# A change to a kernel

A Trainium2 kernel in raw Bass. Each change is traced through the code before it is run; then its result is given, and at the end why.

## The inputs

From the reference program:

~~~python
kernel_name = 'mk_recurrent_d2_jaxref_r4_d43df7'
~~~

The reference program's inputs, by name, type and shape:

~~~text
L0_attn_x: float32 [4, 2048, 256]
L0_attn_Wk: float32 [256, 256]
L0_attn_Wv: float32 [256, 256]
L0_attn_Wr: float32 [256, 256]
L0_attn_Wo: float32 [256, 256]
L0_attn_time_decay: float32 [256]
L0_attn_time_first: float32 [256]
L0_attn_mix_k: float32 [1, 1, 256]
L0_attn_mix_v: float32 [1, 1, 256]
L0_attn_mix_r: float32 [1, 1, 256]
L0_ffn_W1: float32 [256, 1024]
L0_ffn_b1: float32 [1024]
L0_ffn_W2: float32 [1024, 256]
L0_ffn_b2: float32 [256]
L1_attn_W_DQ: float32 [256, 64]
L1_attn_W_UQ: float32 [64, 256]
L1_attn_W_QR: float32 [64, 128]
L1_attn_W_DKV: float32 [256, 64]
L1_attn_W_UK: float32 [64, 256]
L1_attn_W_UV: float32 [64, 256]
L1_attn_W_KR: float32 [256, 8]
L1_attn_W_O: float32 [256, 256]
L1_ffn_W_r: float32 [256, 256]
L1_ffn_W_k: float32 [256, 256]
L1_ffn_W_v: float32 [256, 256]
L1_ffn_mu_r: float32 [256]
L1_ffn_mu_k: float32 [256]
~~~

## The kernel

This version passes the check below. Parts that the changes do not touch are left out, as marked.

~~~python
from contextlib import ExitStack
import numpy as np
import concourse.bass as bass
import concourse.mybir as mybir
F32 = mybir.dt.float32
F16 = mybir.dt.float16
I32 = mybir.dt.int32
ALU = mybir.AluOpType
ACT = mybir.ActivationFunctionType
P = 128
BATCH, SEQ, DIM = 4, 2048, 256
TOKENS = BATCH * SEQ
KT = DIM // P
CH = 512
NCH = TOKENS // CH
CPB = SEQ // CH
TPC = CH // P
INTER = 1024
MT = INTER // P
HEADS, D_H, D_R, LATENT = 16, 16, 8, 64
D_QK = D_H + D_R
GH = 4
GROUPS = HEADS // GH
VW = 32
# ... lines 25 to 37 left out
def layer0(nc, a, x1_d, ident, rows_out, early):
    with ExitStack() as ctx:
        def sb(name, shape, dt=F32):
            return ctx.enter_context(nc.sbuf_tensor(name, shape, dt))
        def sem(name):
            return ctx.enter_context(nc.semaphore(name))
# ... lines 44 to 56 left out
        first = sb("a_first", [P, KT])
# ... lines 58 to 60 left out
        half = sb("a_half", [P, TPC])
        WR, WK, WV, VAL, W1, W2, WO, HID = range(8)
        COLUMNS = HID + 1
# ... lines 64 to 67 left out
        scale = sb("a_scale", [P, COLUMNS])
# ... lines 69 to 107 left out
        ps_a = ctx.enter_context(nc.psum_tensor("a_ps0", [P, 2, CH], F32))
        ps_b = ctx.enter_context(nc.psum_tensor("a_ps1", [P, 2, CH], F32))
        ps_c = ctx.enter_context(nc.psum_tensor("a_ps2", [P, 2, CH], F32))
# ... lines 111 to 130 left out
        stats_done = sem("a_stats_done")
# ... lines 132 to 138 left out
        xn_high = sem("a_xn_high")
# ... lines 140 to 178 left out
        with nc.Block() as block:
# ... lines 180 to 256 left out
            def _(act):
# ... lines 258 to 274 left out
                def xn_of(n, c):
                    s = c % 2
                    if c % CPB == 0:
                        act.wait_ge(consts_set, 2)
                        before = zero_col[:].rearrange("p (h k) o -> p h k o", h=2)
                    else:
                        act.wait_ge(xn_low, n)
                        before = xn_half[:, 1 - s, :, :, CH:CH + 1]
                    act.wait_ge(xt_done, n + 1)
                    nc.scalar.activation(xn_half[:, s, :, :, 0:1], before, ACT.Copy).then_inc(xn_edge, 1)
                    nc.scalar.activation(xn_half[:, s, 0, :, 1:CH + 1], ps_t[:], ACT.Copy, scale=XN_SCALE).then_inc(xn_high, 1)
# ... lines 286 to 294 left out
                def hidden(n, m):
                    act.wait_ge(hid_mm, MT * n + m + 1)
                    act.wait_ge(hid_low, MT * n + m + 1)
                    nc.scalar.activation(hid[:, m % RING, :], ps_a[:, m % 2, :], ACT.Relu, bias=b_1[:, m:m + 1],
                                         scale=hid_scale).then_inc(hid_done, 1)
# ... lines 300 to 332 left out
                for i, (t, column, loaded) in enumerate(((raw_1, W1, ffn_loaded[0]), (raw_2, W2, ffn_loaded[1]), (b_1[:], HID, small_loaded),
                                                         (raw_o, WO, raw_o_loaded))):
                    act.wait_ge(loaded, 16)
# ... lines 336 to 354 left out
                def body(b, c, left):
# ... lines 356 to 360 left out
                    nc.scalar.activation(rwkv_half[:, 0], rwkv[:], ACT.Copy).then_inc(rwkv_high, 1)
# ... lines 362 to 368 left out
            def _(dve):
                for counts_from_one in (bonus_done, rwkv_done, gate_in_done, prod_done):
                    dve.sem_inc(counts_from_one, 1)
                def layernorm(n, c, turn):
                    dve.wait_ge(x_loaded[c % X], 16 * (turn + 1))
                    for j in range(TPC):
                        nc.vector.bn_stats(stats[:, j, :], x[:, c % X, j, :]).then_inc(stats_done, 1)
                def aggregate():
                    for j in range(TPC):
                        nc.vector.bn_aggr(mv[:, j, :], stats[:, j, :]).then_inc(mv_done, 1)
# ... lines 379 to 385 left out
                def xn_low_of(n, c):
                    dve.wait_ge(xn_high, n + 1)
                    nc.vector.scalar_tensor_tensor(xn_half[:, c % 2, 1, :, 1:CH + 1], ps_t[:], XN_SCALE, xn_half[:, c % 2, 0, :, 1:CH + 1],
                                                   ALU.mult, ALU.subtract).then_inc(xn_low, 1)
# ... lines 390 to 424 left out
                def states(n):
                    dve.wait_ge(exp_done, 3 * n + 1)
                    dve.wait_ge(v_done, n + 1)
                    nc.vector.scalar_tensor_tensor(new_v[:], ps_c[:], unscale[:, WV:WV + 1], e_new[:], ALU.mult, ALU.mult).then_inc(new_done, 1)
# ... lines 429 to 439 left out
                    nc.vector.scalar_tensor_tensor(out_num[:], ps_c[:], unscale[:, WV:WV + 1], e_bonus[:], ALU.mult, ALU.mult).then_inc(bonus_done, 1)
# ... lines 441 to 455 left out
                def scales(group, steps):
# ... lines 457 to 459 left out
                    nc.vector.reciprocal(scale[:, group], power[:, group]).then_inc(bound_done, 1)
                    dve.wait_ge(bound_done, steps + 2)
                    nc.vector.tensor_scalar(scale[:, group], scale[:, group], F16_TARGET, None, ALU.mult).then_inc(scale_done, 1)
# ... lines 463 to 465 left out
                dve.wait_ge(stats_done, TPC)
# ... lines 467 to 485 left out
                nc.vector.tensor_scalar(key_scale[:], scale[:, WK:WV], XN_SCALE, None, ALU.mult).then_inc(bound_done, 1)
# ... lines 487 to 489 left out
                dve.wait_ge(stats_done, 2 * TPC)
# ... lines 491 to 509 left out
                nc.vector.tensor_tensor(unscale[:, W1:W2], unscale[:, W1:W2], scale[:, HID:COLUMNS], ALU.mult).then_inc(consts_done, 1)
# ... lines 511 to 516 left out
                dve.wait_ge(stats_done, 3 * TPC)
# ... lines 518 to 523 left out
                def body(b, c, left):
# ... lines 525 to 532 left out
                    if left >= 3:
                        layernorm(n + 3, c + 3, b + (c + 3) // X)
                        dve.wait_ge(stats_done, TPC * (n + 3) + TPC)
# ... lines 536 to 555 left out
            def _(pe):
# ... lines 557 to 577 left out
                def projections(n, c, between=None):
# ... lines 579 to 587 left out
                    project(ps_c, w_v, c).then_inc(v_done, 1)
                def hidden(n, c):
                    for m in range(MT):
# ... lines 591 to 594 left out
                        products(ps_a[:, m % 2, :], [(halves(w_1, k, slice(m * P, (m + 1) * P)),
                                                      [xn_half[:, c % 2, h, k, 1:CH + 1] for h in range(2)])
                                                     for k in range(KT)]).then_inc(hid_mm, 1)
                def ffn(n):
                    pe.wait_ge(dist_done, n + 1)
                    for m in range(MT):
                        pe.wait_ge(hid_low, MT * n + m + 1 + RING)
                        for j in range(TPC):
                            mm = products(ps_ffn[:, j, :], [(halves(hid_half, m, slice(j * P, (j + 1) * P)), halves(w_2, m))],
                                          first=(m == 0 and j % 2 == 0), last=(m == MT - 1 and j % 2 == 1))
# ... lines 605 to 623 left out
                def body(b, c, left):
# ... lines 625 to 636 left out
                    for j in range(TPC):
                        mm = products(ps_out[:, j, :], [(halves(rwkv_half, k, slice(j * P, (j + 1) * P)), halves(w_o, k)) for k in range(KT)])
                    mm.then_inc(out_done, 1)
                    if left >= 1:
                        ffn(n + 1)
                chunks(pe, body)
def scratch(nc):
    def dram(name, shape, dt=F32):
# ... lines 645 to 651 stand in the diff
    }
class RowsOut:
    def __init__(self, ctx, nc):
        self.last = ctx.enter_context(nc.sbuf_tensor("rows_out1", [P, TPC, DIM], F32))
        self.stored = [ctx.enter_context(nc.semaphore(f"rows_stored{i}")) for i in range(2)]
    def add(self, ctx, nc):
        self.slots = (ctx.enter_context(nc.sbuf_tensor("rows_out0", [P, TPC, DIM], F32, side="right")), self.last)
class Scales:
    def __init__(self, ctx, nc):
        self.score = ctx.enter_context(nc.sbuf_tensor("score_scale", [P, 1], F32))
        self.attn = ctx.enter_context(nc.sbuf_tensor("attn_scale", [P, 1], F32))
        self.out = ctx.enter_context(nc.sbuf_tensor("out_unscale", [P, 1], F32))
        self.w_o = ctx.enter_context(nc.sbuf_tensor("w_o_halves", [P, 2, KT, DIM], F16))
class Early:
    def __init__(self, ctx, nc):
        def sb(name, shape):
            return ctx.enter_context(nc.sbuf_tensor(name, shape, F32, side="right"))
        def sem(name):
            return ctx.enter_context(nc.semaphore(name))
        self.x = sb("rows", [P, CPB, TPC, DIM])
# ... lines 672 to 678 left out
        self.raw_kr = sb("b_rawkr", [P, KT, VW + D_R])
# ... lines 680 to 687 left out
    def load_weights(self, sp, a):
        for t, name in self.weights:
            source = a[name]
            if len(t.shape) == 3:
# ... lines 692 to 698 stand in the diff
            return ctx.enter_context(nc.sbuf_tensor(name, shape, dt))
        def sem(name):
            return ctx.enter_context(nc.semaphore(name))
        QW = DIM + 2 * HEADS * D_R
        XS = CPB
# ... lines 704 to 711 left out
        w_c = sb("b_wc", [P, 2, KT, 4 * LATENT], F16)
        w_q = sb("b_wq", [P, 2, QW], F16)
        w_uk = sb("b_wuk", [P, 2, DIM], F16)
        w_kr = sb("b_wkr", [P, 2, KT, VW + D_R], F16)
        w_uv = sb("b_wuv", [P, 2, DIM], F16)
        w_r = sb("b_wr", [P, 2, KT, DIM], F16)
        w_k = sb("b_wk", [P, 2, KT, DIM], F16)
        cos = sb("b_cos", [P, SEQ])
        sin = sb("b_sin", [P, SEQ])
        DQ, DKV, WQ, WUK, WKR, WUV, WR, WK, WO, X, CQ, CKV, Q, K, ATTN = range(15)
# ... lines 722 to 727 left out
        scale = sb("b_scale", [P, ATTN + 1])
# ... lines 729 to 731 left out
        half = sb("b_half", [P, TPC])
# ... lines 733 to 741 left out
        PREVS = 2 * KT + 1
        mix_now = sb("b_mix_now", [P, 2, KT])
        mix_prev = sb("b_mix_prev", [P, 2, KT])
        xn_half = sb("b_xnh", [P, 2, KT, CH], F16)
        x_r, x_k = (sb(f"b_x{n}", [P, KT, CH]) for n in "rk")
        xr_half, xk_half = (sb(f"b_x{n}h", [P, 2, KT, CH], F16) for n in "rk")
        lat = sb("b_lat", [P, 2, CH], F16)
        q_cos = sb("b_qcos", [P, CH])
        q_sin = sb("b_qsin", [P, CH])
        k_cos = sb("b_kcos", [D_R, CH])
        k_sin = sb("b_ksin", [D_R, CH])
        qc = sb("b_qc", [P, 2, 2, KT, CH], F16)
        kc = sb("b_kc", [P, 2, 2, KT, CH], F16)
        qr = sb("b_qr", [P, 2, 2, CH], F16)
        kr = sb("b_kr", [D_R, 2, 2, CH], F16)
        val = sb("b_val", [P, 2, GROUPS, TPC, GH, VW])
        sig_r = sb("b_sigr", [P, TPC, DIM])
        gate = rows_out.slots
        ps_a = ctx.enter_context(nc.psum_tensor("b_ps0", [P, 2, CH], F32))
        ps_b = ctx.enter_context(nc.psum_tensor("b_ps1", [P, 2, CH], F32))
        ps_c = ctx.enter_context(nc.psum_tensor("b_ps2", [P, 2, CH], F32))
        ps_t = ctx.enter_context(nc.psum_tensor("b_ps3", [P, 2, CH], F32))
        ps_val = ps_a[:].rearrange("p a (j d) -> p (a j) d", d=DIM)
        ps_r = ps_b[:].rearrange("p a (j d) -> p (a j) d", d=DIM)
        ps_kv = ps_c[:].rearrange("p a (j d) -> p (a j) d", d=DIM)
        late_loaded = sem("b_late_loaded")
        stored = [sem(f"b_stored{i}") for i in range(2)]
# ... lines 769 to 772 left out
        bound_done = sem("b_bound_done")
# ... lines 774 to 776 left out
        stats_done = sem("b_stats_done")
# ... lines 778 to 781 left out
        prev_done = sem("b_prev_done")
        xn_high = sem("b_xn_high")
        xn_low = sem("b_xn_low")
# ... lines 785 to 796 left out
        kc_mm = sem("b_kc_mm")
# ... lines 798 to 804 left out
        kc_high = sem("b_kc_high")
# ... lines 806 to 811 left out
        qr_sum = sem("b_qr_sum")
        qr_high = sem("b_qr_high")
        qr_low = sem("b_qr_low")
        sig_done = sem("b_sig_done")
        val_done = sem("b_val_done")
        gate_in_done = sem("b_gate_in_done")
        gate_sig_done = sem("b_gate_sig_done")
# ... lines 819 to 826 stand in the diff
        W_C = KT * 2 * LATENT
        normed = ((raw_c[:, :, LEFT], DQ, flat(act_k)[:, 0:W_C].rearrange("p (k n) -> p k n", k=KT)),
                  (raw_c[:, :, RIGHT], DKV, flat(act_k)[:, W_C:2 * W_C].rearrange("p (k n) -> p k n", k=KT)),
                  (raw_uk, WUK, flat(x_k)[:, 0:DIM]), (raw_uv, WUV, flat(x_k)[:, DIM:2 * DIM]),
                  (raw_kr, WKR, x_r[:, :, 0:VW + D_R]), (mixes[:], X, x_r[:, :, P:P + KT]))
# ... lines 832 to 835 left out
        def chunks(eng, body):
            for b in range(BATCH):
                for c in range(CPB):
                    body(b, c, CPB if b < BATCH - 1 else CPB - 1 - c)
# ... lines 840 to 843 left out
        with nc.Block() as block:
            @block.sync
            def _(sp):
                for s in range(2):
                    sp.sem_inc(stored[s], 16)
                for s in range(2):
                    sp.wait_ge(rows_out.stored[s], 16 * NCH // 2 + 16)
                sp.dma_start(x[:, XS - 1], x_v3[XS - 1]).then_inc(x_loaded[XS - 1], 16)
                sp.dma_start(cos[:], a["cos"]).then_inc(late_loaded, 16)
                sp.dma_start(sin[:], a["sin"]).then_inc(late_loaded, 16)
                sp.dma_start(w_v[:], a["W1vT"].rearrange("(k p) n -> p k n", p=P)).then_inc(late_loaded, 16)
# ... lines 855 to 874 stand in the diff
                    sp.wait_ge(gate_done, n + 1 + 1)
                    sp.dma_start(gate_v3[n], gate[s][:]).then_inc(rows_out.stored[s], 16)
                def body(b, c, left):
                    n = count(b, c)
                    if left >= XS:
                        sp.wait_ge(xhat_done, TPC * n + TPC)
                        sp.dma_start(x[:, c], x_v3[n + XS]).then_inc(x_loaded[c], 16)
                    store(b, c)
                    if left == CPB - 1:
                        for s in range(2):
                            sp.wait_ge(stored[s], 16 * STORES * CPB // 2 + 16)
                        for part in range(Operands.LOADS):
                            load_group(sp, d, first, 0, 0, part)
                chunks(sp, body)
                for s in range(2):
                    sp.wait_ge(stored[s], 16 * STORES * NCH // 2 + 16)
            @block.gpsimd
            def _(pool):
                for counts_from_one in (kr_low, gate_done):
                    pool.sem_inc(counts_from_one, 1)
                pool.memset(half[:], -0.5).then_inc(consts_set, 1)
# ... lines 896 to 900 left out
                def rstd_of(n):
# ... lines 902 to 906 left out
                    nc.gpsimd.tensor_tensor(rstd[:], var_eps[:], half[:], ALU.pow).then_inc(rstd_done, 1)
                    pool.wait_ge(rstd_done, 4 * n + 3)
                    nc.gpsimd.tensor_tensor(shift[:], shift[:], rstd[:], ALU.mult).then_inc(rstd_done, 1)
                def xr_low_of(n):
                    pool.wait_ge(xr_high, n + 1)
                    nc.gpsimd.tensor_tensor(xr_half[:, 1], x_r[:], xr_half[:, 0], ALU.subtract).then_inc(xr_low, 1)
# ... lines 913 to 915 left out
                for s in range(2):
                    pool.memset(val[:, s].rearrange("p g j h e -> p (g j h) e")[:, :, D_H:D_H + 1], 1.0).then_inc(consts_set, 1)
                rstd_of(1)
                xr_low_of(0)
                def body(b, c, left):
                    n, s = count(b, c), c % 2
                    pool.wait_ge(kr_parts, 2 * n + 2)
                    nc.gpsimd.tensor_tensor(k_cos[:], k_cos[:], k_sin[:], ALU.add).then_inc(kr_sum, 1)
                    pool.wait_ge(relu_done, n + 1)
                    nc.gpsimd.tensor_tensor(act_k[:], relu[:], relu[:], ALU.mult).then_inc(act_done, 1)
                    pool.wait_ge(qr_parts, 2 * n + 2)
# ... lines 927 to 936 stand in the diff
                        nc.gpsimd.tensor_tensor(gate[s][:], gate_in[:], gate_sig[:], ALU.mult).then_inc(gate_done, 1)
                chunks(pool, body)
            @block.scalar
            def _(act):
# ... lines 941 to 947 left out
                def load(name, source):
                    register = act.alloc_register(name)
                    act.load(register, source[0:1].bitcast(I32))
                    return register
                act.wait_ge(bound_done, 12)
                x_scale = load("b_x_scale", scale[:, X:X + 1])
                def normalise(n, c, first=False):
                    act.wait_ge(rstd_done, 4 * n + 4)
                    if not first:
                        act.wait_ge(xt_done, n)
# ... lines 958 to 964 stand in the diff
                    if c % CPB == 0:
                        act.wait_ge(consts_set, 2)
                        before = zero_col[:]
                    else:
                        act.wait_ge(prev_done, PREVS * n)
                        before = edge[:, :, CH:CH + 1]
                    act.wait_ge(mix_done, 2 * KT * n)
                    nc.scalar.activation(edge[:, :, 0:1], before, ACT.Copy).then_inc(prev_done, 1)
                    act.wait_ge(prev_done, PREVS * n + 1)
                    act.wait_ge(bound_done, 15)
                    for i in (1, 0):
# ... lines 976 to 986 stand in the diff
                    nc.scalar.activation(xr_half[:, 0], x_r[:], ACT.Copy).then_inc(xr_high, 1)
                normalise(0, 0, first=True)
                xn_of(0, 0)
                for w, halves, i in parts:
                    nc.scalar.activation(halves[:, 0], w, ACT.Copy, scale=scale[:, i:i + 1]).then_inc(w_high, 1)
                act.wait_ge(scale_done, 1)
# ... lines 993 to 999 stand in the diff
                        act.wait_ge(lat_mm, 2 * n + i + 1)
                        nc.scalar.activation(lat[:, i], ps_a[:, i, :], ACT.Copy, scale=f).then_inc(lat_high, 1)
                latents_high(0)
                def body(b, c, left):
                    n, s = count(b, c), c % 2
                    act.wait_ge(k_mm, n + 1)
                    nc.scalar.activation(relu[:], ps_b[:], ACT.Relu, scale=mix_k_factor).then_inc(relu_done, 1)
# ... lines 1007 to 1020 stand in the diff
                    act.wait_ge(consts_set, 8)
# ... lines 1022 to 1028 stand in the diff
                    act.wait_ge(gate_in_done, n + 1 + 1)
                    nc.scalar.activation(gate_sig[:], gate_in[:], ACT.Sigmoid).then_inc(gate_sig_done, 1)
                chunks(act, body)
            @block.vector
            def _(dve):
                dve.sem_inc(gate_in_done, 1)
                def layernorm(n, c, turn):
                    dve.wait_ge(x_loaded[c % XS], 16 * (turn + 1))
                    for j in range(TPC):
                        nc.vector.bn_stats(stats[:, j, :], x[:, c % XS, j, :]).then_inc(stats_done, 1)
                def aggregate(n):
                    if n:
                        dve.wait_ge(rstd_done, 4 * n - 2)
                    for j in range(TPC):
                        nc.vector.bn_aggr(mv[:, j, :], stats[:, j, :]).then_inc(mv_done, 1)
                def xn_low_of(n):
# ... lines 1045 to 1051 stand in the diff
                        for k in range(KT):
# ... lines 1053 to 1060 stand in the diff
                layernorm(0, 0, 0)
                dve.wait_ge(stats_done, TPC)
                aggregate(0)
                dve.wait_ge(weights_loaded, 16 * early.loads)
                for t, column, sq in normed:
                    nc.vector.tensor_tensor_reduce(out=sq, in0=t, in1=t, scale=1.0, scalar=0.0, op0=ALU.mult, op1=ALU.add,
# ... lines 1067 to 1084 left out
                nc.vector.reciprocal(scale[:], power[:]).then_inc(bound_done, 1)
                nc.vector.tensor_scalar(inverse[:], power[:], 1.0 / F16_TARGET, None, ALU.mult).then_inc(bound_done, 1)
                dve.wait_ge(bound_done, 11)
                nc.vector.tensor_scalar(scale[:], scale[:], F16_TARGET, None, ALU.mult).then_inc(bound_done, 1)
                dve.wait_ge(bound_done, 12)
                nc.vector.tensor_scalar(mix_prev[:], mixes[:], -1.0, 1.0, ALU.mult, ALU.add).then_inc(bound_done, 1)
                nc.vector.tensor_scalar(mix_now[:], mixes[:], scale[:, X:X + 1], None, ALU.mult).then_inc(bound_done, 1)
                dve.wait_ge(bound_done, 13)
                nc.vector.tensor_scalar(mix_prev[:], mix_prev[:], scale[:, X:X + 1], None, ALU.mult).then_inc(bound_done, 1)
                for weight, operand, result in ((DQ, X, CQ), (DKV, X, CKV), (WQ, CQ, Q), (WUK, CKV, K), (WKR, X, K)):
                    nc.vector.tensor_scalar(factor[:, weight:weight + 1], inverse[:, weight:weight + 1], inverse[:, operand:operand + 1],
                                            scale[:, result:result + 1], ALU.mult, ALU.mult).then_inc(bound_done, 1)
# ... lines 1097 to 1100 left out
                nc.vector.tensor_copy(scales.attn[:], scale[:, ATTN:])
                nc.vector.tensor_scalar(scales.out[:], inverse[:, WO:X], inverse[:, ATTN:], None, ALU.mult)
                layernorm(1, 1, 0)
                dve.wait_ge(stats_done, 2 * TPC)
                dve.wait_ge(scale_done, 1)
                aggregate(1)
                for j, (w, halves, i) in enumerate(parts):
                    dve.wait_ge(w_high, j + 1)
                    nc.vector.scalar_tensor_tensor(halves[:, 1], w, scale[:, i:i + 1], halves[:, 0], ALU.mult, ALU.subtract).then_inc(w_low, 1)
                xn_low_of(0)
                mix(0, 0, first=True)
                xk_low_of(0)
                dve.wait_ge(late_loaded, 48)
                def body(b, c, left):
                    n, s, t = count(b, c), c % 2, slice(c * CH, (c + 1) * CH)
                    low = slice(LATENT, 2 * LATENT)
# ... lines 1117 to 1122 left out
                    for t_k, rows, table in ((k_cos, slice(0, D_R), cos), (k_sin, slice(VW, VW + D_R), sin)):
                        nc.vector.scalar_tensor_tensor(t_k[:], ps_t[rows, 0, :], factor[rows, WKR:WKR + 1], table[rows, t],
                                                       ALU.mult, ALU.mult).then_inc(kr_parts, 1)
                    dve.wait_ge(qc_high, n + 1)
                    nc.vector.scalar_tensor_tensor(qc[:, s, 1], ps_c[:], factor[:, WQ:WQ + 1], qc[:, s, 0],
                                                   ALU.mult, ALU.subtract).then_inc(qc_low, 1)
                    for i, (t_q, table) in enumerate(((q_cos, cos), (q_sin, sin))):
# ... lines 1130 to 1147 stand in the diff
                    nc.vector.tensor_tensor(gate_in[:], ps_kv, sig_r[:], ALU.mult).then_inc(gate_in_done, 1)
                    if left == 0:
                        dve.wait_ge(gate_sig_done, n + 1)
                        dve.wait_ge(rows_out.stored[s], 16 * (NCH // 2 + turns(b, c)) + 16)
# ... lines 1152 to 1154 left out
            def _(pe):
# ... lines 1156 to 1176 left out
                def body(b, c, left):
# ... lines 1178 to 1185 left out
                    for m in range(KT):
                        mm = channels(ps_b[:, m, :], w_k, xk_half, slice(m * P, (m + 1) * P))
                    mm.then_inc(k_mm, 1)
                    channels(ps_t[0:VW + D_R, 0, :], w_kr, xn_half, slice(None)).then_inc(kr_mm, 1)
# ... lines 1190 to 1192 left out
                    for m in range(KT):
                        mm = products(ps_c[:, m, :], [(lambda h: w_q[:, h, m * P:(m + 1) * P], lambda h: lat[:, 0])], both)
# ... lines 1195 to 1203 left out
                    for j in range(TPC):
                        if j == TPC // 2:
                            pe.wait_ge(qc_low, n + 1)
                            for m in range(KT):
                                mm = products(ps_c[:, m, :], [(lambda h: w_uk[:, h, m * P:(m + 1) * P], lambda h: lat[:, 1])], both)
                            mm.then_inc(kc_mm, 1)
# ... lines 1210 to 1224 left out
class Operands:
    VPARTS = 4
    LOADS = 4 * GH + VPARTS
    def __init__(self, ctx, nc, slot):
        self.memory = ctx.enter_context(nc.sbuf_tensor(f"c_qk{slot}", [P, 2, 2, SEQ], F16))
        self.q = self.memory[:, 0]
        self.k = self.memory[:, 1]
        self.v = ctx.enter_context(nc.sbuf_tensor(f"c_v{slot}", [P, KEYT, GH * VW], F32))
# ... lines 1233 to 1240 stand in the diff
        sp.dma_start(into.v[:, tiles], d["v"][b, g, :, tiles]).then_inc(into.loaded, 16)
def channel_view(t):
    return t.rearrange("(k p) (n t) -> n p k t", p=P, t=CH)
def token_view(t):
    return t.rearrange("(n j p) c -> n p j c", j=TPC, p=P)
def attention(nc, d, rows_out, score_scale, first, ahead):
    HALF = CH // 2
    HALVES = SEQ // HALF
    TPH = HALF // P
    LAG = 3
# ... lines 1251 to 1253 left out
    BLOCKS = CH // VW
    PARTS = (slice(0, 1), slice(1, GH))
# ... lines 1256 to 1260 left out
        both = [[(c, kt, 0, CH, 0)] for kt in range(TPH * c + 1)]
        tail = [(c, TPH * c + 1, 0, CH - P, P), (c, TPH * high + 1, CH - P, P, CH - P)]
        units = [TPH * high] + list(range(TPH * (c + 1), TPH * high))
        left = units.pop()
# ... lines 1265 to 1273 left out
    for g in range(BATCH * GROUPS):
# ... lines 1275 to 1279 left out
    STEPS = N // (BATCH * GROUPS)
# ... lines 1281 to 1287 left out
    chunks = BATCH * GROUPS * CPB
# ... lines 1289 to 1303 left out
    with ExitStack() as ctx:
        def sb(name, shape, dt=F32):
            return ctx.enter_context(nc.sbuf_tensor(name, shape, dt))
        def sem(name):
            return ctx.enter_context(nc.semaphore(name))
# ... lines 1309 to 1313 left out
        o_norm, stored = ahead.o_norm, ahead.o_stored
        ps_a = ctx.enter_context(nc.psum_tensor("c_ps_a", [P, 1, CH], F32))
        ps_b = ctx.enter_context(nc.psum_tensor("c_ps_b", [P, 2, GH - 1, CH], F32))
# ... lines 1317 to 1327 left out
        with nc.Block() as block:
            @block.sync
            def _(sp):
                for s in range(OUTS):
                    sp.sem_inc(stored[s], 16 * GH)
                for s in range(2):
                    sp.wait_ge(rows_out.stored[s], 16 * NCH + 16)
                def store(e):
                    b, g, c = e // (GROUPS * CPB), e // CPB % GROUPS, e % CPB
                    sp.wait_ge(ot_done, e + 1)
                    for j in range(GH):
                        head = g * GH + j
                        rows = d["attn"][head * D_H:(head + 1) * D_H, b * SEQ:(b + 1) * SEQ].rearrange("r (n t) -> r n t", t=HALF)
                        sp.dma_start(rows[:, c::HALVES - 1 - 2 * c][:, 0:2],
                                     o_norm[VW * j:VW * j + D_H, e % OUTS, :].rearrange("p (n t) -> p n t", t=HALF)).then_inc(stored[e % OUTS], 16)
                def load_rows(i):
# ... lines 1344 to 1346 left out
                    elif i < NCH * TPC + ahead.X_ROWS * TPC:
                        n, j = (i - NCH * TPC) // TPC, i % TPC
                        sp.dma_start(ahead.x1[:, n, j], token_view(d["x1"])[n, :, j]).then_inc(ahead.loaded[n], 16)
                rows_loaded = 0
                for t in range(N + LAG + 5):
# ... lines 1352 to 1357 left out
                    part = step - LAG - 1
# ... lines 1359 to 1366 left out
                    if group == BATCH * GROUPS - 1 and 0 <= part < ahead.ROWS:
                        if part == 0:
                            for o in range(OUTS):
                                sp.wait_ge(stored[o], 16 * GH * (GROUPS * CPB // OUTS) + 16 * GH)
                        sp.dma_start(ahead.attn[:, part], channel_view(d["attn"])[part]).then_inc(ahead.loaded[part], 16)
                assert rows_loaded >= (NCH + ahead.X_ROWS) * TPC
            @block.scalar
            def _(act):
                unscale = act.alloc_register("c_unscale")
                act.load(unscale, score_scale[0:1, 0:1].bitcast(I32))
                for t in range(N):
# ... lines 1378 to 1380 left out
                    nc.scalar.activation(probs[:, t % NPROB, PARTS[0]], ps_a[:], ACT.Exp, scale=unscale).then_inc(exp_a_done, 1)
                    nc.scalar.activation(probs[:, t % NPROB, PARTS[1]], ps_b[:, t % 2], ACT.Exp, scale=unscale).then_inc(exp_b_done, 1)
            @block.vector
            def _(dve):
# ... lines 1385 to 1387 left out
                def reciprocal(e):
                    dve.wait_ge(tok_done, e + 1)
                    nc.vector.reciprocal(recip[:, e % 2], o_tok[:, e % 2, :, D_H]).then_inc(recip_done, 1)
# ... lines 1391 to 1395 left out
                def to_channels(e):
                    dve.wait_ge(norm_done, e + 1)
                    dve.wait_ge(stored[e % OUTS], 16 * GH * (e // OUTS) + 16 * GH)
                    nc.vector.transpose(o_norm[:, e % OUTS, :], o_tok[:, e % 2].rearrange("p k r -> p (k r)")).then_inc(ot_done, 1)
                def clip(t, part):
                    dve.wait_ge(exp_b_done if part.stop == GH else exp_a_done, t + 1)
# ... lines 1402 to 1433 left out
            def _(pe):
# ... lines 1435 to 1445 left out
                def scores(t):
                    g = group_of[t]
                    q, k = slots[g % 2].q, slots[g % 2].k
                    if t == 0 or group_of[t - 1] != g:
                        pe.wait_ge(slots[g % 2].loaded, 16 * Operands.LOADS * (g // 2 + 1))
# ... lines 1451 to 1454 left out
                    for c, kt, at, w, column in steps[t]:
                        for x, n, tokens in queries(q, c, column, w):
                            for i, (hk, hq) in enumerate(TERMS):
                                for j in range(GH):
                                    rows = slice(VW * j, VW * j + D_QK)
                                    into = ps_b[:, t % 2, j - 1, at + x:at + x + n] if j else ps_a[:, 0, at + x:at + x + n]
# ... lines 1461 to 1487 left out
class Ahead:
# ... lines 1489 to 1492 left out
    def __init__(self, ctx, nc):
        def sb(name, shape):
            return ctx.enter_context(nc.sbuf_tensor(name, shape, F32))
        def sem(name):
            return ctx.enter_context(nc.semaphore(name))
# ... lines 1498 to 1503 left out
        self.loaded = [sem(f"d_loaded{i}") for i in range(self.SLOTS)]
def layer1_output(nc, d, scales, ahead, out):
    with ExitStack() as ctx:
        def sb(name, shape, dt=F32):
            return ctx.enter_context(nc.sbuf_tensor(name, shape, dt))
        def sem(name):
            return ctx.enter_context(nc.semaphore(name))
        SLOTS, ROWS, X_ROWS = ahead.SLOTS, ahead.ROWS, ahead.X_ROWS
        OUT, HALVES, SUMS = 4, 4, 4
        LOADS = 16 * 2
        early_rows = 16 * (TPC - 1)
        w_o, gate, loaded = scales.w_o, ahead.gate, ahead.loaded
# ... lines 1516 to 1520 left out
        stored = [sem(f"d_stored{i}") for i in range(OUT)]
# ... lines 1522 to 1533 left out
        with nc.Block() as block:
            @block.sync
            def _(sp):
                for s in range(X_ROWS, SLOTS):
                    sp.dma_start(x1(s), x1_v[s]).then_inc(loaded[s], 16)
                for s in range(ahead.OUTS):
                    sp.wait_ge(ahead.o_stored[s], batch_stored(SLOTS // CPB))
                for s in range(ROWS, SLOTS):
                    sp.dma_start(attn(s), attn_v[s]).then_inc(loaded[s], 16)
                for s in range(ahead.OUTS):
                    sp.wait_ge(ahead.o_stored[s], batch_stored(BATCH))
                for n in range(NCH):
                    sp.wait_ge(sum_done, n + 1)
                    sp.dma_start(out_v[n], prod[:, n % OUT]).then_inc(stored[n % OUT], 16)
                    if n + SLOTS < NCH:
                        sp.dma_start(attn(n % SLOTS), attn_v[n + SLOTS]).then_inc(loaded[n % SLOTS], 16)
                        sp.dma_start(x1(n % SLOTS), x1_v[n + SLOTS]).then_inc(loaded[n % SLOTS], 16)
                for s in range(OUT):
                    sp.wait_ge(stored[s], 16 * NCH // OUT)
# ... lines 1553 to 1565 left out
            def _(act):
                attn_scale = act.alloc_register("d_attn_scale")
                act.load(attn_scale, scales.attn[0:1, 0:1].bitcast(I32))
                for n in range(NCH):
                    act.wait_ge(loaded[n % SLOTS], LOADS * (n // SLOTS + 1) + (early_rows if n % SLOTS < X_ROWS else 0))
                    if n >= HALVES:
                        act.wait_ge(out_mm, n - HALVES + 1)
                    nc.scalar.activation(attn_t[:, n % HALVES, 0], attn(n % SLOTS), ACT.Copy, scale=attn_scale).then_inc(t_high, 1)
# ... lines 1574 to 1599 left out
def build(nc, a, out):
    d = scratch(nc)
    with ExitStack() as ctx:
# ... lines 1603 to 1609 left out
        first = Operands(ctx, nc, 0)
# ... lines 1611 to 1621 left out
    return (np.ascontiguousarray(np.tile(t, (HEADS, 1)).astype(np.float32)) for t in (cos, sin))
# ... lines 1623 to 1656 left out
~~~

## The check

Each version is built for the chip and then run in the instruction-level simulator with its race detector on. The run must end, and the outputs must be finite and agree with the reference within bounds. A version can fail by a data race, a semaphore race, a deadlock, NaN or inf, wrong values, a read of memory that it has not written, or a refusal by the build. The simulator fills memory that was never written with NaN and refuses most reads of bytes that still belong to an earlier tile.

## Change 1, to the kernel above

~~~diff
--- before.py
+++ after.py
@@ -645,7 +645,10 @@
         return nc.dram_tensor(name, shape, dt, kind="Internal").ap()
     return {
         "x1": dram("x1_d", [TOKENS, DIM]),
-        "qk": dram("qk_d", [BATCH, HEADS, VW, 2, 2, SEQ], F16),
+        "qc": dram("qc_d", [BATCH, 2, DIM, SEQ], F16),
+        "qr": dram("qr_d", [BATCH, 2, HEADS * D_R, SEQ], F16),
+        "kc": dram("kc_d", [BATCH, 2, DIM, SEQ], F16),
+        "kr": dram("kr_d", [BATCH, 2, D_R, SEQ], F16),
         "v": dram("v_d", [BATCH, GROUPS, P, KEYT, GH * VW]),
         "gate": dram("gate_d", [TOKENS, DIM]),
         "attn": dram("attn_d", [DIM, TOKENS]),
@@ -692,7 +695,7 @@
                 source = source.rearrange("(k p) n -> p k n", p=P)
             sp.dma_start(t, source).then_inc(self.weights_loaded, 16)
         sp.dma_start(self.mixes[:], a["mixes1"].rearrange("p (m k) -> p m k", m=2)).then_inc(self.weights_loaded, 16)
-STORES = 13
+STORES = 5
 def layer1_projections(nc, a, d, ident, rows_out, early, scales, first):
     with ExitStack() as ctx:
         def sb(name, shape, dt=F32):
@@ -819,8 +822,6 @@
         gate_done = sem("b_gate_done")
         x_v3 = d["x1"].rearrange("(n j p) c -> n p j c", j=TPC, p=P)
         gate_v3 = d["gate"].rearrange("(n j p) c -> n p j c", j=TPC, p=P)
-        content = d["qk"].rearrange("b (m e) r q h t -> b m e r q h t", m=KT)
-        rotary = d["qk"].rearrange("b e r q h t -> b r e q h t")
         LEFT, RIGHT = slice(0, 2 * LATENT), slice(2 * LATENT, 4 * LATENT)
         def flat(t):
             return t[:].rearrange("p k n -> p (k n)")
@@ -855,20 +856,15 @@
                 def store(b, c):
                     n, s, t = count(b, c), c % 2, slice(c * CH, (c + 1) * CH)
                     sp.wait_ge(qc_low, n + 1)
-                    for h in range(2):
-                        for m in range(KT):
-                            sp.dma_start(content[b, m, :, 0:D_H, 0, h, t], qc[:, s, h, m]).then_inc(stored[s], 16)
+                    sp.dma_start(d["qc"][b, :, :, t].rearrange("h (m p) t -> p (h m) t", p=P),
+                                 qc[:, s].rearrange("p h m t -> p (h m) t")).then_inc(stored[s], 16)
                     sp.wait_ge(kr_low, n + 1 + 1)
-                    for h in range(2):
-                        sp.dma_start(rotary[b, D_H:D_QK, :, 1, h, t],
-                                     kr[:, s, h:h + 1].to_broadcast([D_R, HEADS, CH])).then_inc(stored[s], 16)
+                    sp.dma_start(d["kr"][b, :, :, t].rearrange("h p t -> p h t"), kr[:, s]).then_inc(stored[s], 16)
                     sp.wait_ge(kc_low, n + 1)
-                    for h in range(2):
-                        for m in range(KT):
-                            sp.dma_start(content[b, m, :, 0:D_H, 1, h, t], kc[:, s, h, m]).then_inc(stored[s], 16)
+                    sp.dma_start(d["kc"][b, :, :, t].rearrange("h (m p) t -> p (h m) t", p=P),
+                                 kc[:, s].rearrange("p h m t -> p (h m) t")).then_inc(stored[s], 16)
                     sp.wait_ge(qr_low, n + 1)
-                    for h in range(2):
-                        sp.dma_start(d["qk"][b, :, D_H:D_QK, 0, h, t], qr[:, s, h]).then_inc(stored[s], 16)
+                    sp.dma_start(d["qr"][b, :, :, t].rearrange("h p t -> p h t"), qr[:, s]).then_inc(stored[s], 16)
                     sp.wait_ge(val_done, n + 1 + 1)
                     sp.dma_start(d["v"][b, :, :, c * TPC:(c + 1) * TPC, :].rearrange("g p m e -> p g m e"),
                                  val[:, s].rearrange("p g j h e -> p g j (h e)")).then_inc(stored[s], 16)
@@ -927,10 +923,10 @@
                     nc.gpsimd.tensor_tensor(q_cos[:], q_cos[:], q_sin[:], ALU.add).then_inc(qr_sum, 1)
                     pool.wait_ge(kr_high, n + 1)
                     nc.gpsimd.tensor_tensor(kr[:, s, 1, :], k_cos[:], kr[:, s, 0, :], ALU.subtract).then_inc(kr_low, 1)
+                    if left >= 1:
+                        xr_low_of(n + 1)
                     if left >= 2:
                         rstd_of(n + 2)
-                    if left >= 1:
-                        xr_low_of(n + 1)
                     if left >= 1:
                         pool.wait_ge(gate_sig_done, n + 1)
                         pool.wait_ge(rows_out.stored[s], 16 * (NCH // 2 + turns(b, c)) + 16)
@@ -958,7 +954,7 @@
                     for j in range(TPC):
                         nc.scalar.activation(xhat[:, j, :], x[:, c % XS, j, :], ACT.Identity, bias=shift[:, j:j + 1],
                                              scale=rstd[:, j:j + 1]).then_inc(xhat_done, 1)
-                def xn_of(n, c):
+                def xn_of(n, c, between=None):
                     act.wait_ge(xt_done, n + 1)
                     nc.scalar.activation(xn_half[:, 0], ps_t[:], ACT.Copy, scale=x_scale).then_inc(xn_high, 1)
                     edge = prev[:].rearrange("p i k t -> p (i k) t")
@@ -976,11 +972,14 @@
                         for k in range(KT):
                             nc.scalar.activation(prev[:, i, k, 1:CH + 1], ps_t[:, k, :], ACT.Copy,
                                                  scale=mix_prev[:, i, k:k + 1]).then_inc(prev_done, 1)
-                def mixed_high(n, first=False):
+                        if i and between:
+                            between()
+                def xk_high_of(n, first=False):
                     act.wait_ge(mix_done, 2 * KT * n + KT)
                     if not first:
                         act.wait_ge(k_mm, n)
                     nc.scalar.activation(xk_half[:, 0], x_k[:], ACT.Copy).then_inc(xk_high, 1)
+                def xr_high_of(n, first=False):
                     act.wait_ge(mix_done, 2 * KT * n + 2 * KT)
                     if not first:
                         act.wait_ge(r_mm, n)
@@ -993,7 +992,8 @@
                 c_factor, q_factor, k_factor, v_factor, r_factor, mix_k_factor = (
                     load(f"b_factor{i}", factor[:, i:i + 1]) for i in (DQ, WQ, WUK, WUV, WR, WK))
                 ckv_factor = load("b_factor_ckv", factor[:, DKV:DKV + 1])
-                mixed_high(0, first=True)
+                xk_high_of(0, first=True)
+                xr_high_of(0, first=True)
                 normalise(1, 1)
                 def latents_high(n):
                     for i, f in enumerate((c_factor, ckv_factor)):
@@ -1007,14 +1007,15 @@
                     act.wait_ge(stored[s], 16 * STORES * turns(b, c) + 16)
                     act.wait_ge(qc_mm, n + 1)
                     nc.scalar.activation(qc[:, s, 0], ps_c[:], ACT.Copy, scale=q_factor).then_inc(qc_high, 1)
-                    if left >= 1:
-                        xn_of(n + 1, c + 1)
-                    act.wait_ge(kc_mm, n + 1)
-                    nc.scalar.activation(kc[:, s, 0], ps_c[:], ACT.Copy, scale=k_factor).then_inc(kc_high, 1)
+                    def keys_high():
+                        act.wait_ge(kc_mm, n + 1)
+                        nc.scalar.activation(kc[:, s, 0], ps_c[:], ACT.Copy, scale=k_factor).then_inc(kc_high, 1)
+                    if left >= 1:
+                        xn_of(n + 1, c + 1, keys_high)
+                    else:
+                        keys_high()
                     act.wait_ge(kr_sum, n + 1)
                     nc.scalar.activation(kr[:, s, 0, :], k_cos[:], ACT.Copy).then_inc(kr_high, 1)
-                    act.wait_ge(qr_sum, n + 1)
-                    nc.scalar.activation(qr[:, s, 0, :], q_cos[:], ACT.Copy).then_inc(qr_high, 1)
                     act.wait_ge(r_mm, n + 1)
                     nc.scalar.activation(sig_r[:], ps_r, ACT.Sigmoid, scale=r_factor).then_inc(sig_done, 1)
                     act.wait_ge(val_mm, n + 1)
@@ -1022,7 +1023,11 @@
                     nc.scalar.activation(val[:, s, :, :, :, 0:D_H].rearrange("p g j h e -> p g (j h) e"),
                                          ps_val.rearrange("p j (g h e) -> p g j h e", g=GROUPS, h=GH), ACT.Copy, scale=v_factor).then_inc(val_done, 1)
                     if left >= 1:
-                        mixed_high(n + 1)
+                        xk_high_of(n + 1)
+                    act.wait_ge(qr_sum, n + 1)
+                    nc.scalar.activation(qr[:, s, 0, :], q_cos[:], ACT.Copy).then_inc(qr_high, 1)
+                    if left >= 1:
+                        xr_high_of(n + 1)
                         latents_high(n + 1)
                     if left >= 2:
                         normalise(n + 2, c + 2)
@@ -1045,7 +1050,7 @@
                     dve.wait_ge(xn_high, n + 1)
                     nc.vector.scalar_tensor_tensor(xn_half[:, 1], ps_t[:], scale[:, X:X + 1], xn_half[:, 0],
                                                    ALU.mult, ALU.subtract).then_inc(xn_low, 1)
-                def mix(n, c, between=None, first=False):
+                def mix(n, c, first=False):
                     if not first:
                         dve.wait_ge(xr_low, n)
                     for i, t in ((1, x_k), (0, x_r)):
@@ -1053,8 +1058,6 @@
                             dve.wait_ge(prev_done, PREVS * n + 1 + (KT + k + 1 if i == 0 else k + 1))
                             nc.vector.scalar_tensor_tensor(t[:, k, :], ps_t[:, k, :], mix_now[:, i, k:k + 1],
                                                            prev[:, i, k, 0:CH], ALU.mult, ALU.add).then_inc(mix_done, 1)
-                        if i and between:
-                            between()
                 def xk_low_of(n):
                     dve.wait_ge(xk_high, n + 1)
                     nc.vector.tensor_tensor(xk_half[:, 1], x_k[:], xk_half[:, 0], ALU.subtract).then_inc(xk_low, 1)
@@ -1130,18 +1133,22 @@
                         dve.wait_ge(qr_mm, 2 * n + i + 1)
                         nc.vector.scalar_tensor_tensor(t_q[:], ps_a[:, i, :], factor[:, WQ:WQ + 1], table[:, t],
                                                        ALU.mult, ALU.mult).then_inc(qr_parts, 1)
+                    if left >= 1:
+                        xn_low_of(n + 1)
                     dve.wait_ge(kc_high, n + 1)
                     nc.vector.scalar_tensor_tensor(kc[:, s, 1], ps_c[:], factor[:, WUK:WUK + 1], kc[:, s, 0],
                                                    ALU.mult, ALU.subtract).then_inc(kc_low, 1)
+                    if left >= 1:
+                        mix(n + 1, c + 1)
+                    if left >= 2:
+                        layernorm(n + 2, c + 2, b + (c + 2) // XS)
+                    if left >= 1:
+                        xk_low_of(n + 1)
+                    if left >= 2:
+                        dve.wait_ge(stats_done, TPC * (n + 2) + TPC)
+                        aggregate(n + 2)
                     dve.wait_ge(qr_high, n + 1)
                     nc.vector.tensor_tensor(qr[:, s, 1, :], q_cos[:], qr[:, s, 0, :], ALU.subtract).then_inc(qr_low, 1)
-                    if left >= 2:
-                        layernorm(n + 2, c + 2, b + (c + 2) // XS)
-                        dve.wait_ge(stats_done, TPC * (n + 2) + TPC)
-                    if left >= 1:
-                        xn_low_of(n + 1)
-                        mix(n + 1, c + 1, (lambda: aggregate(n + 2)) if left >= 2 else None)
-                        xk_low_of(n + 1)
                     dve.wait_ge(kv_mm, n + 1)
                     dve.wait_ge(sig_done, n + 1 + 1)
                     dve.wait_ge(gate_done, n + 1)
@@ -1233,8 +1240,15 @@
         self.loaded = ctx.enter_context(nc.semaphore(f"c_loaded{slot}"))
 def load_group(sp, d, into, b, g, part):
     if part < 4 * GH:
-        j, kind, half = part // 4, part // 2 % 2, part % 2
-        sp.dma_start(into.memory[VW * j:VW * j + D_QK, kind, half], d["qk"][b, g * GH + j, 0:D_QK, kind, half]).then_inc(into.loaded, 16)
+        j, name, rotary = part // 4, "qk"[part // 2 % 2], part % 2
+        head, rows = g * GH + j, slice(VW * j + (D_H if rotary else 0), VW * j + (D_QK if rotary else D_H))
+        if not rotary:
+            source = d[name + "c"][b, :, head * D_H:(head + 1) * D_H, :]
+        elif name == "q":
+            source = d["qr"][b, :, head * D_R:(head + 1) * D_R, :]
+        else:
+            source = d["kr"][b]
+        sp.dma_start((into.q if name == "q" else into.k)[rows], source.rearrange("h r t -> r h t")).then_inc(into.loaded, 16)
     else:
         n = KEYT // Operands.VPARTS
         tiles = slice((part - 4 * GH) * n, (part - 4 * GH + 1) * n)
~~~

### Trace

1. Hunks in order.
   - `scratch`: `qk` becomes `qc`, `qr`, `kc`, `kr` (DRAM).
   - `STORES` goes from 13 to 5.
   - The `content` and `rotary` views are removed.
   - `store`: new DMAs on `stored[s]`.
   - Pool: `xr_low_of(n + 1)` now precedes `rstd_of(n + 2)`.
   - ACT: `xn_of` gains `between`; `mixed_high` splits into `xk_high_of` and `xr_high_of`; `keys_high` runs inside `xn_of`; the `qr_high` copy moves behind `xk_high_of(n + 1)`.
   - DVE: `mix` loses `between`; `xn_low_of` moves before `kc_low`; `mix`, `layernorm`, `xk_low_of`, `aggregate` follow, then `qr_low`.
   - `load_group`: reads the four new tensors, still `into.loaded`.

2. Store count. `store` now issues qc, kr, kc, qr and v: 5 DMAs, 80 per chunk, equal to `STORES = 5`. The old count was 4+2+4+2+1 = 13. `stored[s]` starts at 16. A slot serves 2 chunks per batch, so `16 * STORES * CPB // 2 + 16` = 176 stands for batch 0, and the final wait is 16·5·16//2+16 = 656, which is 8 chunks per slot.

3. Can 176 be filled by later stores while an early one is unfinished, as DMA engines finish independently? ACT waits `stored[s] >= 16 * STORES * turns(b, c) + 16` before `qc_high`. Slot 0 at turn 1 needs 96, at turn 2 needs 176. SP's first store of that chunk waits `qc_low`, which waits `qc_high`. So every store of turn 2 is issued after 176 has been reached, and 176 is unambiguous. The Trainium skill's DMA page warns about shared semaphores in flight; this chain supplies the needed full-count wait.

4. Store shapes. `d["qc"][b, :, :, t]` is [2, 256, 512]. In `p (h m) t` the h step is 256·2048 and the m step 128·2048 with m = 2, so the two merge into 4 equal steps. The SBUF side `qc[:, s]` has h step 2·512 and m step 512, merging to 4 also. Both are [128, 4, 512]. kr: [8, 2, 512] on both sides. qr: [128, 2, 512] on both. All are F16, so no cast on the SP queue; partitions come from dim 0 and the last dim is contiguous.

5. Load contents. Parts 0..15 give j = part//4, name by part//2%2, rotary by part%2. Part 0: rows 0..15 from `qc` head rows, [16, 2, 2048], into `into.q[rows]`, also [16, 2, 2048]. Part 1: rows 16..23 from `qr` rows head·8..+8. Part 3: rows 16..23 of k from `kr[b]`, [8, 2, 2048]. Part 15: j = 3, rows 112..119. All 24 rows of each head and both halves are covered, and `LOADS` stays 20. Head mapping: the old `(m e) r` had channel m·128+e·16+r = head·16+r, matching `head * D_H`; rotary was head·8+r, matching `head * D_R`. k's rotary part was broadcast on store and is now shared on load: same values.

6. Who writes the new DRAM before the first load? Batch 0 group 0 is loaded under the 176 waits on both slots; every chunk of batch 0 is then stored. Its reads touch index 0 of each tensor while stores still touch batch 3. The remaining groups are loaded in a later block, after SP's 656 waits.

7. DVE `xn_low_of(n + 1)` before `kc_low`: a cycle? It needs `xn_high` n+2. ACT reaches it after `qc_high`, then `xt_done` n+2. In the old text ACT's `xn_of` stood before `kc_high`, which `kc_low` needs, so transposes cannot have depended on `kc_low(n)`. `kr_parts` and `qr_parts` are still emitted before it. At n=0: ACT copies xn, then writes prev for i=1, and only then waits `kc_mm >= 1`. PE's kc product waits `qc_low >= 1`, emitted before `qr_parts` on DVE. No cycle.

8. Counts through `xn_of(1)`: prev_done is 5 after chunk 0; the edge makes 6, i=1 makes 7 and 8, `kc_high` rises, then i=0 makes 9 and 10. DVE `kc_low` needs only `kc_high`; `mix(1)` waits 5+1+1 = 7, 8, then 9, 10. ACT's own wait `mix_done >= 2 * KT * 1` = 4 is met by chunk 0's mix. These agree. In the last chunk (n=15, left=0), `keys_high()` is called directly and DVE skips the next-chunk work.

9. Could the delayed `qr_high(n)` block? ACT waits mix_done 4(n+1)+2, which DVE supplies after `kc_low`; then qr_sum n+1, which Pool supplies before `kr_low` and `xr_low_of`. Pool's `kr_low` needs `kr_high`, placed before sig on ACT. Pool's `xr_low_of(n+1)` needs `xr_high(n+1)`, right after `qr_high`. DVE reaches `qr_low` after `xk_low_of(n+1)`, whose `xk_high` precedes `qr_high` on ACT. Each dependence goes backward in the other queue.

10. Does `normalise(n + 2)` loop? It needs rstd_done 4(n+2)+4 from Pool's `rstd_of(n+2)`, behind `xr_low_of(n+1)` and `aggregate(n+2)`. The latter follows `xk_low_of(n+1)` and waits rstd_done 4n+6, met by `rstd_of(n+1)`. Layernorm's x slot n+2 was requested by SP in body n-2, or up front. `latents_high(n+1)` needs PE's latents, whose `xn_low(n+1)` is now earlier.

11. Buffers across the moves. `q_cos`: DVE overwrites it in body n+1, after its own `qr_low(n)`, which waited `qr_high(n)` and through it `qr_sum`. `x_k`: `mix(n+1)` follows `xk_low_of(n)`, which waited `xk_high`. `x_r`: `wait_ge(xr_low, n)` is kept in `mix`. `xk_half` and `xr_half`: the `k_mm` and `r_mm` waits are kept. `lat`: ACT has passed `kc_mm` and `val_mm` before `latents_high`. `kc` and `qr` slots are covered by the `stored[s]` wait at the top. `stats`: `stats_done` is still waited between bn_stats and `aggregate`.

12. PSUM. PE's next `kr` product overwrites `ps_t`; it follows `k_mm`, whose `xk_half` low part comes from `xk_low_of(n+1)`, still after `xn_low` and all of `mix` on DVE. Does anything lean on `xn_low(n+1)` implying `kc_low(n)`, now lost, for `ps_c` and its alias `ps_kv`? PE's waits before kv are in lines left out; `kc_low` is incremented for some waiter besides SP perhaps, but that is not visible. `gate_in` still comes after `kc_low` on DVE, so the next `ps_c` use behind it stays protected. ACT and DVE both reading `ps_t` was already possible between `xn_low` and the prev copies; the Trainium skill's PSUM page calls simultaneous reads a collision on the chip, but this overlap was present at `xn_low_of(0)` too, so the change adds no new kind of access.

13. Weighing. No cycle, count mismatch or wrong shape was found. The riskiest access is PE's write into `ps_c` after the early `xn_low`, whose wait is unprinted. The riskiest new printed access is the `qc` store and its reload, closed by ACT's `stored[s]` wait and SP's 176 and 656 waits. The forecast is a pass.

Verdict before the run: it passes the check (chance of passing: 84 in 100).

### Result

The version failed with a data race.

~~~text
PsumBankConflict: PSUM bank conflict (core 0): Activation READ(b_ps3) and the earlier DVE READ(b_ps3) both use PSUM bank 6, partitions 0-31, and nothing orders them: the earlier instruction is DVE instruction #700 and engine Activation is only synchronized with DVE instructions through #696.
Prior Instruction I-8604 : DVE TensorScalarPtr wait:S[b_xn_high]>=2 out=[dt.float16@b_xnh_set+1024:[[2048, 128], [1, 1024]]] in=[dt.float32@b_ps3_set:[[1024, 128], [1, 1024]], dt.float32@b_scale_set+9:[[15, 128], [1, 1]], dt.float16@b_xnh_set:[[2048, 128], [1, 1024]]] op0=AluOpType.mult reverse0=False op1=AluOpType.subtract reverse1=False apply_transpose=False is_tensor_scalar_addr=False is_scalar_tensor_tensor=True is_tensor_tensor_scan=False negate_second_output=False  update:S[b_xn_low]++1
Current Instruction I-7816 : ACT Activation wait:S[b_bound_done]>=15 out=[dt.float32@b_prev_set+1027:[[2052, 128], [1, 512]]] in=[dt.float32@b_ps3_set:[[1024, 128], [1, 512]], 0, dt.float32@b_mix_prev_set+2:[[4, 128], [1, 1]], 0] func=ActivationFunctionType.Copy  update:S[b_prev_done]++1
~~~

## Trying a fix

The message pairs two reads of `b_ps3`, which is `ps_t`: DVE's `xn_low_of(1)`, waiting `xn_high` 2, and ACT's copy into `prev` at element 1027 = 1026 + 1, so i=1, k=0 of `xn_of(1, 1)`. DVE's read waits only for the `xn_high` copy, and none of ACT's waits before its copy is for `xn_low_of(1)`. Before the change `xn_low_of(n + 1)` followed DVE's waits on `kc_high` and `qr_high`, which ACT raised after all of `xn_of`; chunk 0 has `w_high`. Moving `xn_low_of` ahead lost that, contrary to step 12. The same slip stands in `mix`: `kc_high` now rises before the i=0 copies, so the i=1 mixes can share their banks. DVE must see all PREVS increments before its first read. Waiting in `xn_low_of` covers both; an ACT wait on `xn_low` would deadlock at chunk 0 and miss `mix`.

~~~diff
--- before.py
+++ after.py
@@ -1049,4 +1049,5 @@
                 def xn_low_of(n):
                     dve.wait_ge(xn_high, n + 1)
+                    dve.wait_ge(prev_done, PREVS * (n + 1))
                     nc.vector.scalar_tensor_tensor(xn_half[:, 1], ps_t[:], scale[:, X:X + 1], xn_half[:, 0],
                                                    ALU.mult, ALU.subtract).then_inc(xn_low, 1)
~~~

Chunk n supplies `PREVS` = 5 increments, so the wait is met after its last copy, also at chunk 0, and every DVE read of `ps_t` in `xn_low_of` and `mix` follows it. Through `keys_high` DVE now also waits for `kc_mm`, which needs `qc_low`, raised earlier; the old order already put `kc_mm` before `xn_low`, so no cycle is expected. The remaining risk is a second fault hidden behind the first, likely around left-out PE waits. Chance of passing: 83 in 100.

The patched version passed the check.

The pass confirms that the added wait removes the reported conflict; the `mix` pair was never reported, so its cure rests on the code, and nothing ran on a chip. It is a cure. "DVE must see all PREVS increments" is too strong: ACT waits on `xn_low` for n of at least 1 and on `mix_done` could order the pairs the other way. Given up: `kc_low` now also waits for the i=0 copies.

## Why change 1 failed

The deciding rule is in the Trainium skill's PSUM page: ScalarE and VectorE reads of one bank and quadrant that overlap raise `PSUM_COLLISION` and give wrong data, so a run on a chip could go wrong. Neither access has to be a write for an order to be needed. Before the change, DVE's waits on `kc_high` and `qr_high` gave that order in the body, and its `w_high` waits gave it in the prologue.

The trace in hindsight. The trace's forecast was wrong. Step 12 named the very pair and dismissed it: "this overlap was present at `xn_low_of(0)` too". That is false, because DVE first runs `dve.wait_ge(w_high, j + 1)` for every part, and ACT raises `w_high` only after `xn_of(0, 0)`. The step's "was already possible between `xn_low` and the prev copies" is false for the body too, where the waits on `kc_high` and `qr_high` ruled it out. The step never listed the waits that `xn_low_of` was lifted over.

Step 7 had the ACT order right (xn, i=1 copies, then the wait on `kc_mm`) but used it only to look for a cycle.

Step 8 checked `mix(1)` waiting for 7, 8, 9, 10 as counts only. At 7, DVE may read `ps_t[:, 0, :]` for i=1 while ACT's i=0, k=0 copy of the same bank is still to come. By the printed lines this is a second unordered pair, which the run did not report. The patched version does not have it, because `xn_low_of` waits for all five increments before `mix` starts.

To carry over. When a PSUM read is moved earlier past waits on another engine, list which of that engine's reads and writes of the same bank and quadrant those waits had placed before it. Do the same when the other engine raises the awaited semaphore earlier among its own accesses. On trn2, ScalarE and VectorE reads of one bank and quadrant need an order even though neither writes.
